# A change to a kernel

A Trainium2 kernel in Tile. Each change is traced through the code before it is run; then its result is given, and at the end why.

## The inputs

From the reference program:

~~~python
kernel_name = 'mk_adj_preln_d2_adj_512_cc55c8'
def setup_inputs(seed: int = 0):
    np.random.seed(seed)
    _w = jnp.asarray
    def _rec_inputs():
        import jax
        import jax.numpy as jnp
        _gk = jax.random.key(seed)
        x = -0.001547 + 1.001 * jax.random.normal(jax.random.fold_in(_gk, 1), (128, 128, 512), jnp.float32)
        _w = (1.0 + jnp.arange(128, dtype=jnp.float32)) ** -0.5
        _w = _w / _w.mean()
        _pij = jnp.clip(0.03125 * _w[:, None] * _w[None, :], 0.0, 1.0)
        _a = jax.random.uniform(jax.random.fold_in(_gk, 2), (128, 128)) < _pij
        _a = jnp.logical_or(_a, jnp.swapaxes(_a, -1, -2))
        _a = jnp.logical_or(_a, jnp.eye(128, dtype=bool))
        _af = _a.astype(jnp.float32)
        _af = _af * jax.random.uniform(jax.random.fold_in(_gk, 3), (128, 128), jnp.float32, 0.05, 0.237401)
        adj = _af
        return x, adj
    x, adj = _rec_inputs()
    def _L0_gnn_setup():
        import jax, jax.numpy as jnp
        import numpy as np
        key = jax.random.key(seed)
        k1, k2, k3, k4 = jax.random.split(key, 4)
        B, D, N = (4, 128, 512)
        scale = 1.0 / np.sqrt(2 * D)
        x = jax.random.normal(k1, (B, D, N), dtype=jnp.float32)
        W1 = jax.random.normal(k2, (D, D), dtype=jnp.float32) * scale
        W2 = jax.random.normal(k3, (D, D), dtype=jnp.float32) * scale
        b = jax.random.normal(k4, (D,), dtype=jnp.float32) * scale
        return {'x': x, 'W1': W1, 'W2': W2, 'b': b}
    _L0_gnn_all = _L0_gnn_setup()
    _L0_gnn_in = {k: v for k, v in _L0_gnn_all.items() if k in ('b', )}
    del _L0_gnn_all
    def _L1_gnn_setup():
        import jax, jax.numpy as jnp
        import numpy as np
        B, N, D = (4, 2048, 512)
        H, HD = (8, 64)
        key = jax.random.key(seed)
        ks = jax.random.split(key, 6)
        x = jax.random.normal(ks[0], (B, N, D), dtype=jnp.float32)
        adj = (jax.random.uniform(ks[1], (N, N)) < 0.1).astype(jnp.float32)
        adj = jnp.maximum(adj, jnp.eye(N, dtype=jnp.float32))
        s = 0.02
        Wq = jax.random.normal(ks[2], (D, H * HD), dtype=jnp.float32) * s
        Wk = jax.random.normal(ks[3], (D, H * HD), dtype=jnp.float32) * s
        Wv = jax.random.normal(ks[4], (D, H * HD), dtype=jnp.float32) * s
        bq = jnp.zeros((H * HD,), dtype=jnp.float32)
        bk = jnp.zeros((H * HD,), dtype=jnp.float32)
        bv = jnp.zeros((H * HD,), dtype=jnp.float32)
        return {'x': x, 'adj': adj, 'Wq': Wq, 'bq': bq, 'Wk': Wk, 'bk': bk, 'Wv': Wv, 'bv': bv}
    _L1_gnn_all = _L1_gnn_setup()
    _L1_gnn_in = {k: v for k, v in _L1_gnn_all.items() if k in ('Wq', 'bq', 'Wk', 'bk', 'Wv', 'bv', )}
    del _L1_gnn_all
    return {
        "x": x,
        "adj": adj,
        "L0_gnn_b": _L0_gnn_in["b"],
        "L1_gnn_Wq": _L1_gnn_in["Wq"],
        "L1_gnn_bq": _L1_gnn_in["bq"],
        "L1_gnn_Wk": _L1_gnn_in["Wk"],
        "L1_gnn_bk": _L1_gnn_in["bk"],
        "L1_gnn_Wv": _L1_gnn_in["Wv"],
        "L1_gnn_bv": _L1_gnn_in["bv"],
    }
~~~

## The kernel

This version passes the check below. Parts that the changes do not touch are left out, as marked.

~~~python
from contextlib import ExitStack
import concourse.bass as bass
import concourse.tile as tile
from concourse import mybir
from concourse.masks import make_identity
from concourse._compat import with_exitstack
F32 = mybir.dt.float32
I32 = mybir.dt.int32
AF = mybir.ActivationFunctionType
ALU = mybir.AluOpType
AX = mybir.AxisListType
PSUM = bass.MemoryType.PSUM
P = 128
G = 4
H, HD = 8, 64
HE = HD + 1
# ... lines 17 to 21 left out
def general(ctx, tc, x, b0_sb, bq_sb, bk_sb, bv_sb, w, W, adj_sb, adjT, ident, mhalf, out):
    nc = tc.nc
    for name in "qkv":
        nc.sync.dma_start(W[name], w[name].rearrange("(c p) f -> p c f", p=P))
    B, D, N = x.shape
    sb = ctx.enter_context(tc.tile_pool(name="gen", bufs=1))
    ps = ctx.enter_context(tc.tile_pool(name="gen_ps", bufs=1, space=PSUM))
    mask = sb.tile([P, D], F32, name="g_mask")
    nc.vector.tensor_scalar(mask, adj_sb, 0.0, -1e9, op0=ALU.is_equal, op1=ALU.mult)
    mask_h = mask.unsqueeze(1).to_broadcast([P, H, D])
    with tc.For_i(0, B) as b:
        xt = sb.tile([P, N], F32, name="g_x")
# ... lines 34 to 42 left out
        hn = sb.tile([P, N], F32, name="g_hn")
        nc.vector.tensor_scalar(hn, xt, mv[:, 0:1], 0.0, op0=ALU.subtract, op1=ALU.max)
        nc.scalar.activation(hn, hn, AF.Copy, scale=rstd)
        ph = ps.tile([P, NC, D], F32, name="g_ph")
        for c in range(NC):
            nc.tensor.transpose(ph[:, c, :], hn[:, c * P : (c + 1) * P], ident)
        hT = sb.tile([P, NC, D], F32, name="g_hT")
        nc.scalar.copy(hT, ph)
        pa = ps.tile([P, N], F32, name="g_pa")
# ... lines 52 to 55 left out
        nc.vector.tensor_scalar(c_sb, amax, b0_sb, 0.0, op0=ALU.add, op1=ALU.max)
        qkT = []
        for name, bias, scale in (("q", bq_sb, HD ** -0.5), ("k", bk_sb, 1.0)):
            t = sb.tile([P, NC, D], F32, name=f"g_{name}T")
            for f in range(NC):
                pp = ps.tile([P, D], F32, name="g_pp")
# ... lines 62 to 66 left out
                nc.vector.tensor_scalar(
                    t[:, f, :], pp, bias[:, f : f + 1], scale, op0=ALU.add, op1=ALU.mult
                )
            qkT.append(t)
        pv = ps.tile([P, N], F32, name="g_pa")
# ... lines 72 to 75 left out
        v = sb.tile([P, N], F32, name="g_v")
        nc.vector.tensor_add(v, pv, bv_sb)
        psc = ps.tile([P, 2, NC, D], F32, name="g_psc")
        for f in range(NC):
            for j in range(2):
                r = slice(j * HD, (j + 1) * HD)
# ... lines 82 to 84 left out
        w = sb.tile([P, H, D], F32, name="g_w")
        nc.vector.tensor_tensor(
            w, psc.rearrange("p j f d -> p (j f) d"), mask_h, op=ALU.add
# ... lines 88 to 91 left out
        for h in range(H):
            nc.scalar.activation(
                w[:, h, :], w[:, h, :], AF.Exp, bias=nmax[:, h : h + 1],
# ... lines 95 to 98 left out
        wT = sb.tile([P, H, D], F32, name="g_wT")
        for half in range(2):
            pw = ps.tile([P, NC, D], F32, name="g_ph")
# ... lines 102 to 104 left out
        pav = ps.tile([P, NC, 2, HD], F32, name="g_pav")
        for j in range(2):
            for f in range(NC):
                h = 2 * f + j
                nc.tensor.matmul(
                    pav[:, f, j, :], wT[:, j * NC + f, :], v[:, h * HD : (h + 1) * HD],
                    start=True, stop=True,
                )
        o = sb.tile([P, NC, 2, HD], F32, name="g_o")
        nc.vector.tensor_tensor(
            o, pav,
            rs.rearrange("p j f -> p f j").unsqueeze(3).to_broadcast([P, NC, 2, HD]),
            op=ALU.mult,
        )
        y = sb.tile([P, N], F32, name="g_y")
        nc.vector.scalar_tensor_tensor(
            y, xt, c_sb, o.rearrange("p f j d -> p (f j d)"), op0=ALU.add, op1=ALU.add
        )
        nc.sync.dma_start(out[bass.ds(b, 1)].rearrange("b p n -> p (b n)"), y)
@with_exitstack
def tile_adj_preln_d2(
    ctx: ExitStack,
    tc: tile.TileContext,
    x: bass.AP,
    adj: bass.AP,
    b0: bass.AP,
    wq: bass.AP,
    bq: bass.AP,
    wk: bass.AP,
    bk: bass.AP,
    wv: bass.AP,
    bv: bass.AP,
    out: bass.AP,
):
    nc = tc.nc
    B, D, N = x.shape
    NG = B // G
    T = G * D
    HT2 = T // 2
    const = ctx.enter_context(tc.tile_pool(name="const", bufs=1))
# ... lines 145 to 151 stand in the diff
    bv_sb = const.tile([P, N], F32, name="bv_sb")
    ident = const.tile([P, P], F32, name="ident")
    mhalf = const.tile([P, 1], F32, name="mhalf")
    adjT = const.tile([P, D], F32, name="adjT")
    live = const.tile([P, D], F32, name="live")
    RS = const.tile([P, B, H], F32, name="RS")
    ones = const.tile([P, 1], F32, name="ones")
    flag = const.tile([1, 1], I32, name="flag")
    V = const.tile([P, G, H, HE], F32, name="v")
    def fast(ctx):
        xpool = ctx.enter_context(tc.tile_pool(name="xpool", bufs=7))
        proj = ctx.enter_context(tc.tile_pool(name="proj", bufs=2))
        one = ctx.enter_context(tc.tile_pool(name="one", bufs=1))
        work = ctx.enter_context(tc.tile_pool(name="work", bufs=4))
        tmp = ctx.enter_context(tc.tile_pool(name="tmp", bufs=2))
        stat = ctx.enter_context(tc.tile_pool(name="stat", bufs=6))
        ps = ctx.enter_context(tc.tile_pool(name="ps", bufs=1, space=PSUM))
        CNT, w_of, O = [], {}, {}
        X, HN, TB, HT, HB, H2, QT, KT, C, AMAX, WA, RSTD, NMR, PR = ({} for _ in range(14))
        def bank(k):
            return ps.tile([P, 512], F32, name=f"bk{k}")
        def x_of(b):
            return X[b // 2][:, b % 2, :]
        def load(p):
            X[p] = xpool.tile([P, 2, N], F32, name="xp")
            nc.sync.dma_start(X[p], x[2 * p : 2 * p + 2].rearrange("b p n -> p b n"))
        def load_w(eng, name, h):
            src = dict(q=wq, k=wk, v=wv)[name]
            eng.dma_start(
                W[name][:, 2 * h : 2 * h + 2, :],
                src[2 * h * P : (2 * h + 2) * P].rearrange("(c p) f -> p c f", p=P),
            )
        nc.vector.memset(mhalf, -0.5)
        nc.scalar.dma_start(adj_sb, adj)
        for p in range(2):
            X[p] = xpool.tile([P, 2, N], F32, name="xp")
        for i in range(G):
            nc.sync.dma_start(x_of(i), x[i])
        nc.scalar.activation(live[:, 0:1], mhalf, AF.Copy)
        for name in "qkv":
            for h in range(2):
                load_w(nc.sync, name, h)
        nc.gpsimd.dma_start(b0_sb, b0.rearrange("(p o) -> p o", o=1))
        nc.gpsimd.dma_start(bq_sb, bq.rearrange("(c p) -> p c", p=P), allow_slow_non_contiguous=True)
        nc.gpsimd.dma_start(bk_sb, bk.rearrange("(c p) -> p c", p=P), allow_slow_non_contiguous=True)
        nc.gpsimd.dma_start(bv_sb, bv.rearrange("(o f) -> o f", o=1).to_broadcast([P, N]))
        for p in range(2, 5):
# ... lines 199 to 201 left out
        nc.gpsimd.memset(V[:, :, :, HD:HE], 1.0)
        pt = bank(0)
        nc.tensor.transpose(pt[:, :D], adj_sb, ident)
        nc.scalar.copy(adjT, pt[:, :D])
        live_h = live.unsqueeze(1).to_broadcast([P, NC, D])
        def norm(m):
            g, i = divmod(m, G)
            if i == 0:
                HT[g] = proj.tile([P, G, NC, D], F32, name="hT")
                AMAX[g] = stat.tile([P, G], F32, name="amax")
                C[g] = stat.tile([P, G], F32, name="c")
            if m < G:
                if m == 0:
                    O[0] = one.tile([P, G, N], F32, name="o")
                HN[m] = O[0][:, m]
            else:
                HN[m] = work.tile([P, N], F32, name="hn", bufs=3)
# ... lines 219 to 228 left out
        def norm_act(m):
            HN[m] = work.tile([P, N], F32, name="hn", bufs=3)
            neg = stat.tile([P, 1], F32, name="neg", bufs=2)
            sq = stat.tile([P, 1], F32, name="sq", bufs=2)
            nc.scalar.activation(HN[m], x_of(m), AF.Copy, scale=-1.0 / N, accum_out=neg)
            nc.scalar.activation(HN[m], x_of(m), AF.Square, bias=neg, accum_out=sq)
            ve = stat.tile([P, 1], F32, name="ve")
            nc.gpsimd.tensor_scalar(ve, sq, 1.0 / N, EPS, op0=ALU.mult, op1=ALU.add)
# ... lines 237 to 240 left out
        def norm_end(m, bv=True):
            nc.scalar.activation(HN[m], x_of(m), AF.Relu, scale=RSTD[m], bias=NMR[m])
            if m >= G and bv:
                add_bv(m)
        def add_bv(m):
            x_m = x_of(m)
            nc.gpsimd.tensor_tensor(x_m, x_m, bv_sb, op=ALU.add)
        def blocks(m):
            g, i = divmod(m, G)
# ... lines 250 to 254 left out
        def move(m):
            g, i = divmod(m, G)
# ... lines 257 to 263 left out
        def transposes(m):
            g, i = divmod(m, G)
            ph = bank(3 + i % 2).rearrange("p (c d) -> p c d", c=NC)
            for c in range(NC):
                nc.tensor.transpose(ph[:, c], HN[m][:, c * P : (c + 1) * P], ident)
            nc.scalar.copy(HT[g][:, i], ph)
        def adjacency(m):
            g, i = divmod(m, G)
            pa = bank(7 if g > 0 else 5 + i % 2)
            nc.tensor.matmul(pa, adjT, HN[m], start=True, stop=True)
            nc.vector.reduce_max(AMAX[g][:, i : i + 1], pa, axis=AX.X)
            if i == G - 1:
                nc.vector.tensor_scalar(C[g], AMAX[g], b0_sb, 0.0, op0=ALU.add, op1=ALU.max)
        def h_quarters(g):
            if g in HB:
                return
            t = HT[g]
            t1 = t[:, 2:4, 0:2]
            if g == 0:
                t1 = one.tile([P, 4, D], F32, name="h23").rearrange("p (t c) d -> p t c d", t=2)
            HB[g] = dict(
                t1=t1,
                b11=t[:, 0:2, 0:2], b12=t[:, 2:4, 0:2], b21=t[:, 0:2, 2:4], b22=t[:, 2:4, 2:4]
            )
        def h_sum(g, k):
            o, a, b = ("t3 b22 b12", "t1 b12 b11", "t2 b22 t1", "t4 b21 t2")[k].split()
            h_quarters(g)
            if o != "t1":
                HB[g][o] = one.tile([P, 2, 2, D], F32, name=f"hs{k}")
# ... lines 293 to 300 stand in the diff
                (t[:, 3], b[:, 1, 0], t[:, 2]),
            ):
                nc.gpsimd.tensor_tensor(o, x, y, op=ALU.subtract)
# ... lines 304 to 314 stand in the diff
                    (s[2], s[0], ALU.subtract, a[:, 0, 0]),
                    (s[1], a[:, 0, 0], ALU.subtract, a[:, 1, 0]),
                    (s[3], a[:, 0, 1], ALU.subtract, s[2]),
                ):
                    eng.tensor_tensor(o, x, y, op=op)
        def weight_sum(eng, n, k):
            if k == 0:
                w = W[n]
                WA[n] = dict(
                    a11=w[:, 0:2, 0:HT2], a21=w[:, 0:2, HT2:N],
                    a12=w[:, 2:4, 0:HT2], a22=w[:, 2:4, HT2:N],
                    **{f"s{j + 1}": WS[n][:, j] for j in range(4)},
                )
            o, a, op, b = ("s1 a21 + a22", "s2 s1 - a11", "s3 a11 - a21", "s4 a12 - s2")[k].split()
            eng.tensor_tensor(
                WA[n][o], WA[n][a], WA[n][b], op=ALU.add if op == "+" else ALU.subtract
            )
        def weight_sums(eng, n):
            for k in range(4):
                weight_sum(eng, n, k)
# ... lines 335 to 346 stand in the diff
                o = (QT if self.n == "q" else KT)[self.g]
# ... lines 348 to 368 stand in the diff
                if self.n == "v":
                    nc.scalar.copy(out, self.view(bank))
                    return
                bias = bq_sb if self.n == "q" else bk_sb
                for r in range(2):
                    nc.scalar.activation(
# ... lines 375 to 525 stand in the diff
            h = HT[0][:, 2 * t : 2 * t + 2]
            pq = bank(2 * t + f).rearrange("p (r n) -> p r n", r=2)
            for r in range(2):
                for c in range(NC):
                    nc.tensor.matmul(
                        pq[:, r, :], W["q"][:, c, (2 * f + r) * P : (2 * f + r + 1) * P],
                        h[:, :, c], start=r == 0 and c == 0, stop=r == 1 and c == NC - 1,
                        skip_group_check=True,
                    )
            for r in range(2):
                k = 2 * f + r
                nc.scalar.activation(
                    QT[0][:, k, t * HT2 : (t + 1) * HT2], pq[:, r], AF.Identity,
                    bias=bq_sb[:, k : k + 1],
                )
        def spare_tile():
            t = proj.tile([P, NQ, 2, NC, Q], F32, name="tb")
            return t.rearrange("p a i c r -> p (a i c r)")
        def scores(g):
            for i in range(G):
                psc = [bank(2 * i + j).rearrange("p (f d) -> p f d", f=NC) for j in range(2)]
                for f in range(NC):
                    for j in range(2):
                        r = slice(j * HD, (j + 1) * HD)
                        nc.tensor.matmul(
                            psc[j][:, f, :],
                            KT[g][r, f, i * D : (i + 1) * D],
                            QT[g][r, f, i * D : (i + 1) * D],
                            start=True, stop=True,
                        )
                w = w_of[g * G + i] = work.tile([P, 2, NC, D], F32, name="w")
                for j in range(2):
                    nc.scalar.activation(w[:, j], psc[j], AF.Exp, scale=HD ** -0.5)
        def mask(eng, b, j):
            w = w_of[b]
            eng.tensor_tensor(w[:, j], w[:, j], live_h, op=ALU.mult)
        def apply(g, n_last=G):
            o = O[g] = one.tile([P, G, N], F32, name="o")
            parts = []
            for i in range(G):
                b = g * G + i
                w = w_of.pop(b)
                if i % n_last == 0:
                    last = bank(7 if i == 0 else 0)
                main = bank(3 + i)
                for h in range(H):
                    pav, c = (main, h * HE) if h < H - 1 else (last, i % n_last * HE)
                    for k in range(2):
                        r = slice(k * HD, (k + 1) * HD)
# ... lines 575 to 578 left out
                parts.append((
                    main[:, 0 : 7 * HE].rearrange("p (h e) -> p h e", e=HE),
                    RS[:, b, 0:7],
                    o[:, i, 0 : 7 * HD].rearrange("p (h d) -> p h d", d=HD),
                ))
                if i % n_last == n_last - 1:
                    i0 = i + 1 - n_last
                    parts.append((
                        last[:, 0 : n_last * HE].rearrange("p (i e) -> p i e", e=HE),
                        RS[:, b + 1 - n_last : b + 1, 7],
                        o[:, i0 : i + 1, 7 * HD : N],
                    ))
            for po, rs, oo in parts:
                nc.vector.reciprocal(rs, po[:, :, HD])
                nc.vector.tensor_tensor(
                    oo, po[:, :, 0:HD],
                    rs.unsqueeze(2).to_broadcast([P, rs.shape[1], HD]), op=ALU.mult,
                )
        def add_c(b):
            x_b = x_of(b)
            nc.scalar.activation(x_b, x_b, AF.Identity, bias=C[b // G][:, b % G : b % G + 1])
        def residual(b, eng=nc.vector):
            y = O[b // G][:, b % G]
            eng.tensor_tensor(y, x_of(b), y, op=ALU.add)
            nc.sync.dma_start(out[b], y)
        def count(b0, b1):
            r = RS[:, b0:b1].rearrange("p b h -> p (b h)")
            ok = (spare_tile() if b0 == 0 else live)[:, 0 : (b1 - b0) * H]
            cnt = const.tile([P, 1], F32, name=f"cnt{len(CNT)}")
            CNT.append(cnt)
            nc.vector.tensor_single_scalar(ok, r, SUM_LO, op=ALU.is_ge)
            nc.vector.scalar_tensor_tensor(
                ok, r, SUM_HI, ok, op0=ALU.is_le, op1=ALU.mult, accum_out=cnt
            )
        def next_norms(m):
            return {
                0: [(norm_end, m, False), (norm_end, m + 1, False)],
                1: [(blocks, m)], 2: [(blocks, m + 1)],
                4: [(adjacency, m)], 5: [(move, m + 1)], 7: [(adjacency, m + 1), (norm_act, m + 2)],
                8: [(norm_end, m + 2), (add_bv, m), (add_bv, m + 1)],
                13: [(norm_act, m + 3)], 14: [(norm_end, m + 3)], 16: [(adjacency, m + 2)],
            }
        with tc.manual_schedule():
            for m in range(G):
                norm(m)
                if m < 2:
                    norm_end(m)
            transposes(0)
            transposes(1)
            norm_end(2)
            norm_end(3)
            nc.vector.tensor_single_scalar(live, adjT, 0.0, op=ALU.not_equal)
            adjacency(0)
            adjacency(1)
            transposes(2)
            transposes(3)
            weight_sums(nc.gpsimd, "v")
            plain_q(0, 0)
            weight_sums(nc.vector, "k")
            for k in range(4):
                h_sum(0, k)
            adjacency(2)
            norm(G)
            norm_end(G)
            plain_q(0, 1)
            norm(G + 1)
            norm_end(G + 1)
            adjacency(3)
            plain_q(1, 0)
            blocks(G)
            blocks(G + 1)
            move(G + 1)
            plain_q(1, 1)
            k = Products(0, "k")
            more = {
                0: [(adjacency, G), (norm, G + 2), (norm_end, G + 2)],
                1: [(norm, G + 3), (norm_end, G + 3), (blocks, G + 2)],
                2: [(adjacency, G + 1)], 3: [(blocks, G + 3), (move, G + 3)],
                4: [(adjacency, G + 2)], 5: [(adjacency, G + 3)],
            }
            for s, p in enumerate((k.p1, k.p6, k.p2, k.p7, k.p5, k.p4, k.p3)):
                p()
                for f, m in more.get(s, ()):
                    f(m)
            weight_sums(nc.gpsimd, "q")
            weight_blocks(nc.gpsimd, "q")
            for g in range(NG):
                b = g * G
# ... lines 667 to 687 stand in the diff
                m = b + 2 * G
                if g + 1 < NG:
                    if g > 0:
                        blocks(m - 2)
                        blocks(m - 1)
                        move(m - 1)
                        for i in range(G):
                            residual(b - G + i, nc.gpsimd)
                    if m < B:
                        norm(m)
                        norm(m + 1)
                    else:
                        count(0, b)
# ... lines 701 to 711 stand in the diff
                            for what in l:
                                add(s, *what)
                    for k, s in enumerate((8, 9, 9, 10, 10, 13, 14, 15)):
                        add(s, mask, nc.gpsimd, b + k // 2, k % 2)
                    if g + 2 < NG:
                        add(0, load, 2 * g + 5)
                    if g + 3 < NG:
                        add(8, load, 2 * g + 6)
                else:
                    for k, s in enumerate((0, 0, 0, 0, 2, 2, 3, 4)):
                        add(s, mask, nc.vector, b + k // 2, k % 2)
                    for i, s in enumerate((0, 0, 0, 1)):
                        add(s, residual, b - G + i)
# ... lines 725 to 734 stand in the diff
                    for p in ps_:
                        p()
                    for f, *args in todo[s]:
                        f(*args)
            g = NG - 1
            apply(g, 2)
            count(B - 2 * G, B)
            for i in range(G):
                residual(g * G + i, nc.gpsimd if i < 2 else nc.vector)
            pc = bank(1)
            for k in range(2):
                nc.tensor.matmul(pc[0:1, 0:1], CNT[k], ones, start=k == 0, stop=k == 1)
            nc.scalar.copy(flag, pc[0:1, 0:1])
    with ExitStack() as c:
        fast(c)
    n_ok = nc.values_load(flag[0:1, 0:1])
    with tc.If(n_ok != B * D * H):
        with ExitStack() as c:
            w = dict(q=wq, k=wk, v=wv)
            general(c, tc, x, b0_sb, bq_sb, bk_sb, bv_sb, w, W, adj_sb, adjT, ident, mhalf, out)
_INS = [
    "x", "adj", "L0_gnn_b", "L1_gnn_Wq", "L1_gnn_bq", "L1_gnn_Wk", "L1_gnn_bk",
    "L1_gnn_Wv", "L1_gnn_bv",
]
_OUTS = [((128, 128, 512), "float32")]
def kernel(**inputs):
    import numpy as _np
    import concourse.bacc as _bacc
# ... lines 763 to 767 left out
    for name in _INS:
        a = _np.ascontiguousarray(inputs[name])
        arrays[f"in_{name}_dram"] = a
        args.append(nc.dram_tensor(f"in_{name}_dram", a.shape, _mybir.dt.from_np(a.dtype), kind="ExternalInput").ap())
    for i, (shape, dtype) in enumerate(_OUTS):
        dt = _mybir.dt.from_np(_np.dtype(dtype))
        args.append(nc.dram_tensor(f"out_{i}_dram", shape, dt, kind="ExternalOutput").ap())
# ... lines 775 to 779 left out
~~~

## The check

Each version is built for the chip and then run in the instruction-level simulator with its race detector on. The run must end, and the outputs must be finite and agree with the reference within bounds. A version can fail by a data race, a semaphore race, a deadlock, NaN or inf, wrong values, a read of memory that it has not written, or a refusal by the build. The simulator fills memory that was never written with NaN and refuses most reads of bytes that still belong to an earlier tile. Tile gives a tile its slot at its first write; tiles of one tag take their slots in the order in which the code first writes them, while other ready work may be reordered; a deadlock over slots is found when the kernel is built.

## Change 1, to the kernel above

~~~diff
--- before.py
+++ after.py
@@ -145,7 +145,9 @@
     adj_sb = const.tile([P, D], F32, name="adj_sb")
     W = {n: const.tile([P, NC, N], F32, name=f"w{n}_sb") for n in "qkv"}
     WS = {n: const.tile([P, 4, 2, N // 2], F32, name=f"s{n}_sb") for n in "qkv"}
-    WB = {n: const.tile([P, 3, 4, P], F32, name=f"ss{n}_sb") for n in "qkv"}
+    WB = {
+        n: const.tile([P, 4 if n == "v" else 3, 4, P], F32, name=f"ss{n}_sb") for n in "qkv"
+    }
     b0_sb = const.tile([P, 1], F32, name="b0_sb")
     bq_sb = const.tile([P, NC], F32, name="bq_sb")
     bk_sb = const.tile([P, NC], F32, name="bk_sb")
@@ -293,8 +295,9 @@
             nc.vector.tensor_sub(HB[g][o], HB[g][a], HB[g][b])
         def h_blocks(g, k):
             h_quarters(g)
-            b = HB[g]["t4 b22 b21 t1".split()[k]].rearrange("p t c d -> p c t d")
-            t = H2[g, k] = one.tile([P, 4, D], F32, name=f"h2{k}")
+            b = HB[g]["t4 b22 b21 t1 t3".split()[k]].rearrange("p t c d -> p c t d")
+            t = one.tile([P, 4, D], F32, name=f"h2{k}")
+            H2[g, k] = [t[:, e] for e in range(4)]
             for o, x, y in (
                 (t[:, 0:2], b[:, :, 1], b[:, 0]),
                 (t[:, 2], b[:, 1, 1], t[:, 0]),
@@ -304,11 +307,15 @@
         def w_blocks(n, k):
             if k < 3:
                 return [WB[n][:, k, e] for e in range(4)]
-            a = WA[n]["a21"]
-            return [a[:, e // 2, e % 2 * P : (e % 2 + 1) * P] for e in range(4)]
-        def weight_blocks(eng, n, ks=(3, 2, 0, 1)):
+            if k == 3:
+                a = WA[n]["a21"]
+                return [a[:, e // 2, e % 2 * P : (e % 2 + 1) * P] for e in range(4)]
+            if n == "v":
+                return [WB[n][:, 3, e] for e in range(4)]
+            return [WA[n][a][:, 0, P : 2 * P] for a in "a22 s4 a12 s1".split()]
+        def weight_blocks(eng, n, ks=(3, 2, 0, 1, 4)):
             for k in ks:
-                a = WA[n]["a22 s4 a12 s1".split()[k]].rearrange("p c (o f) -> p o c f", o=2)
+                a = WA[n]["a22 s4 a12 s1 s3".split()[k]].rearrange("p c (o f) -> p o c f", o=2)
                 s = w_blocks(n, k)
                 for o, x, op, y in (
                     (s[0], a[:, 1, 0], ALU.add, a[:, 1, 1]),
@@ -335,12 +342,15 @@
         class Products:
             def __init__(self, g, n):
                 self.g, self.n = g, n
-                self.fifth = False
+                self.run, self.five = {}, {}
                 self.k0 = 3 if n == "q" else 0
                 if n == "q":
                     QT[g] = one.tile([P, NC, T], F32, name="qT")
                 elif n == "k":
                     KT[g] = one.tile([P, NC, T], F32, name="kT")
+                o_t = "(o d) -> p {} o t d" if n == "v" else "(t d) -> p {} o t d"
+                r = "t" if n == "v" else "o"
+                self.bk = lambda x: x.rearrange(f"p {r} " + o_t.format(""), d=D)
             def dst(self, f, t):
                 if self.n == "v":
                     return V[:, 2 * t : 2 * t + 2, 4 * f : 4 * f + 4, 0:HD]
@@ -348,21 +358,18 @@
                 return o[:, 2 * f : 2 * f + 2, t * HT2 : (t + 1) * HT2]
             def view(self, ap):
                 return ap.rearrange("p r (h d) -> p r h d", d=HD) if self.n == "v" else ap
-            def mm(self, bank, a, b, first=False, between=None):
+            def mm(self, bank, a, b, first=False, parts=range(4)):
                 a, b = WA[self.n][a], HB[self.g][b]
-                for r in range(2):
-                    if r == 1 and between is not None:
-                        between()
-                    for c in range(2):
-                        if self.n == "v":
-                            lhs, rhs = b[:, r, c], a[:, c]
-                        else:
-                            lhs, rhs = a[:, c, r * P : (r + 1) * P], b[:, :, c]
-                        nc.tensor.matmul(
-                            bank[:, r, :], lhs, rhs,
-                            start=first and r == 0 and c == 0, stop=r == 1 and c == 1,
-                            skip_group_check=True,
-                        )
+                for i in parts:
+                    r, c = divmod(i, 2)
+                    if self.n == "v":
+                        lhs, rhs = b[:, r, c], a[:, c]
+                    else:
+                        lhs, rhs = a[:, c, r * P : (r + 1) * P], b[:, :, c]
+                    nc.tensor.matmul(
+                        bank[:, r, :], lhs, rhs, start=first and i == 0, stop=i == 3,
+                        skip_group_check=True,
+                    )
             def bank(self, k):
                 return bank(self.k0 + k).rearrange("p (r n) -> p r n", r=2)
             def biased(self, out, bank, f):
@@ -375,151 +382,160 @@
                         out[:, r], bank[:, r], AF.Identity,
                         bias=bias[:, 2 * f + r : 2 * f + r + 1],
                     )
-            def add(self, out, bank, more):
-                nc.vector.tensor_tensor(out, self.view(bank), self.view(more), op=ALU.add)
+            def more(self, to, what):
+                nc.vector.tensor_tensor(to, to, what, op=ALU.add)
             def p1(self):
                 self.a = self.bank(0)
                 self.mm(self.a, "a11", "b11", True)
-                self.pf = tmp.tile([P, 2, HT2], F32, name="p1a", bufs=1)
-                nc.scalar.copy(self.pf, self.a)
-                self.u = tmp.tile([P, 2, 2, HT2], F32, name="u")
+                self.u = tmp.tile([P, 3, 2, HT2], F32, name="u", bufs=1)
+                nc.scalar.copy(self.u[:, 0], self.a)
                 if self.n == "v":
-                    nc.scalar.copy(self.u[:, 0], self.a)
+                    nc.scalar.copy(self.u[:, 1], self.a)
                 else:
-                    self.biased(self.u[:, 0], self.a, 1)
+                    self.biased(self.u[:, 1], self.a, 1)
             def add_pf(self, out, bank, f):
                 if self.n == "v":
-                    nc.vector.tensor_tensor(out, bank, self.pf, op=ALU.add)
+                    nc.vector.tensor_tensor(out, bank, self.u[:, 0], op=ALU.add)
                     return
                 bias = bq_sb if self.n == "q" else bk_sb
                 for r in range(2):
                     nc.vector.scalar_tensor_tensor(
-                        out[:, r], bank[:, r], bias[:, 2 * f + r : 2 * f + r + 1], self.pf[:, r],
-                        op0=ALU.add, op1=ALU.add,
+                        out[:, r], bank[:, r], bias[:, 2 * f + r : 2 * f + r + 1],
+                        self.u[:, 0, r], op0=ALU.add, op1=ALU.add,
                     )
+            def add(self, out, bank, more):
+                nc.vector.tensor_tensor(out, self.view(bank), self.view(more), op=ALU.add)
+            def p6a(self, parts=range(4)):
+                if 0 in parts:
+                    self.b = self.bank(1)
+                self.mm(self.b, "s2", "t2", True, parts)
+            def end6(self):
+                self.add_pf(self.u[:, 2], self.b, 0)
             def p6(self):
-                self.b = self.bank(1)
-                if self.fifth:
-                    self.mm(self.b, "s2", "t2", True, self.p5t)
-                else:
-                    self.mm(self.b, "s2", "t2", True)
-                    self.add_pf(self.u[:, 1], self.b, 0)
-            def p5s(self):
-                self.fifth = True
-                self.block_views()
-                self.c = self.bank(2)
-                self.scr = bank(6).rearrange("p (m k d) -> p m k d", m=2, k=2)
-                self.run = self.scr[:, 1, 0]
-                c = self.bk(self.c)
-                self.block(self.run, 3, 1)
-                self.block(c[:, 1, 1], 3, 5, start=True)
-                pf = self.bk(self.pf)
-                self.more(pf[:, 0, 0], self.run)
-                self.more(pf[:, 0, 1], c[:, 1, 1])
-            def p5t(self):
-                self.block(self.run, 3, 6)
-                self.more(self.bk(self.pf)[:, 0, 1], self.run)
-            def p5u(self):
-                self.block(self.run, 3, 7)
-                to = self.bk(self.pf)[:, 1]
-                self.more(to, self.run.unsqueeze(1).to_broadcast(to.shape))
-                self.add_pf(self.u[:, 1], self.b, 0)
+                self.p6a()
+                self.end6()
             def p2(self):
                 self.mm(self.a, "a12", "b21")
+                self.end2()
+            def end2(self):
                 self.biased(self.dst(0, 0), self.a, 0)
             def p7(self):
-                self.mm(self.b, "s3", "t3", between=self.p2b if self.fifth else None)
-                self.u3 = tmp.tile([P, 2, HT2], F32, name="u3", bufs=1)
-                self.add_pf(self.u3, self.b, 1)
-            def hb(self, k):
-                return HB[self.g]["t4 b22 b21 t1".split()[k]].rearrange("p t c d -> p c t d")
-            def block_views(self):
-                self.wa = [
-                    WA[self.n][k].rearrange("p c (o f) -> p o c f", o=2)
-                    for k in ("a22", "s4", "a12", "s1")
-                ]
-                self.s = [w_blocks(self.n, k) for k in range(4)]
-                o_t = "(o d) -> p {} o t d" if self.n == "v" else "(t d) -> p {} o t d"
-                r = "t" if self.n == "v" else "o"
-                self.ub = self.u.rearrange(f"p k {r} " + o_t.format("k"), d=D)
-                self.bk = lambda x: x.rearrange(f"p {r} " + o_t.format(""), d=D)
+                self.mm(self.b, "s3", "t3")
+                self.end7()
+            def end7(self):
+                self.add_pf(self.u[:, 0], self.b, 1)
+            def p5(self):
+                self.c = self.bank(2)
+                self.mm(self.c, "s1", "t1", True)
+                self.end5()
+            def end5(self):
+                self.add(self.dst(1, 1), self.c, self.u[:, 0])
+            def p4(self):
+                self.mm(self.b, "a22", "t4")
+                self.end4()
+            def end4(self):
+                self.add(self.dst(1, 0), self.b, self.u[:, 1])
+            def p3(self):
+                self.mm(self.c, "s4", "b22")
+                self.end3()
+            def end3(self):
+                self.add(self.dst(0, 1), self.c, self.u[:, 2])
+            def parts_of(self, k):
+                i = {4: 0, 3: 1, 2: 2, 5: 3, 7: 4}[k]
+                a = WA[self.n]["a22 s4 a12 s1 s3".split()[i]].rearrange("p c (o f) -> p o c f", o=2)
+                b = HB[self.g]["t4 b22 b21 t1 t3".split()[i]].rearrange("p t c d -> p c t d")
+                return a, b, w_blocks(self.n, i), H2[self.g, i]
             def block_mm(self, out, w, h, start=False):
                 lhs, rhs = (h, w) if self.n == "v" else (w, h)
                 nc.tensor.matmul(out, lhs, rhs, start=start, stop=True, skip_group_check=True)
-            def blocks_in(self, bank, k):
-                a, b, s, t = self.wa[k], self.hb(k), self.s[k], H2[self.g, k]
-                self.block_mm(bank[:, 0, 0], a[:, 0, 1], b[:, 1, 0])
-                self.block_mm(bank[:, 0, 1], s[3], b[:, 1, 1])
-                self.block_mm(bank[:, 1, 0], a[:, 1, 1], t[:, 3])
-            def block(self, out, k, m, start=False):
-                if m == 1:
-                    self.block_mm(out, self.wa[k][:, 0, 0], self.hb(k)[:, 0, 0], start=k != 1)
+            def inner(self, k):
+                x = self.bk({5: self.c, 3: self.c, 7: self.b, 4: self.b, 2: self.a}[k])
+                a, b, s, t = self.parts_of(k)
+                self.block_mm(x[:, 0, 0], a[:, 0, 1], b[:, 1, 0])
+                self.block_mm(x[:, 0, 1], s[3], b[:, 1, 1])
+                self.block_mm(x[:, 1, 0], a[:, 1, 1], t[3])
+            def sums(self, k):
+                if k == 5:
+                    self.c = self.bank(2)
+                    return self.scr[:, 1, 0], self.bk(self.c)[:, 1, 1]
+                if k in (3, 4):
+                    return self.scr[:, 0, 4 - k], self.scr[:, 1, 4 - k]
+                return self.x[:, k // 7, 0], self.x[:, k // 7, 1]
+            def first(self, k, start=False):
+                if k == 5:
+                    self.scr = bank(6).rearrange("p (m k d) -> p m k d", m=2, k=2)
+                if k == 7:
+                    x = bank(2 if self.n == "q" else 5)
+                    self.x = x.rearrange("p (k m d) -> p k m d", k=2, m=2)
+                a, b, s, t = self.parts_of(k)
+                self.run[k], self.five[k] = self.sums(k)
+                self.block_mm(self.run[k], a[:, 0, 0], b[:, 0, 0], start)
+                self.block_mm(self.five[k], s[0], t[0], k == 5)
+            def sixth(self, k):
+                a, b, s, t = self.parts_of(k)
+                self.block_mm(self.run[k], s[2], t[2])
+            def seventh(self, k):
+                a, b, s, t = self.parts_of(k)
+                self.block_mm(self.run[k], s[1], t[1])
+            def more(self, to, what):
+                while len(what.shape) < len(to.shape):
+                    what = what.unsqueeze(1)
+                nc.vector.tensor_tensor(to, to, what.to_broadcast(to.shape), op=ALU.add)
+            def to(self, k, o, t):
+                o_t = "(o d) -> p {} o t d" if self.n == "v" else "(t d) -> p {} o t d"
+                r = "t" if self.n == "v" else "o"
+                if k == 2:
+                    d = self.dst(0, 0)
+                    if self.n == "v":
+                        return d.rearrange("p t (o h) d -> p o t h d", o=2)[:, o, t]
+                    return d.rearrange("p o (t d) -> p o t d", t=2)[:, o, t]
+                if k == 5:
+                    return self.bk(self.u[:, 0])[:, o, t]
+                u = self.u[:, 0:2] if k == 7 else self.u[:, 1:3]
+                return u.rearrange(f"p k {r} " + o_t.format("k"), d=D)[:, :, o, t]
+            def add_blocks(self, k, o, t, m):
+                if k == 4:
+                    what = self.scr[:, 1 if m == 5 else 0]
+                    for i in range(2):
+                        for j in range(2):
+                            if (o == i or o == slice(0, 2)) and (t == j or t == slice(0, 2)):
+                                to = self.to(4, i, j)
+                                nc.vector.tensor_tensor(to, to, what, op=ALU.add)
+                    return
+                what = self.five[k] if m == 5 else self.run[k]
+                if self.n == "v" and k == 2:
+                    what = what.rearrange("p (h d) -> p h d", d=HD)
+                self.more(self.to(k, o, t), what)
+            def first_to(self, k):
+                self.add_blocks(k, 0, 0, 1)
+                if k == 5:
+                    self.add_blocks(k, 0, 1, 5)
                 else:
-                    e = {5: 0, 6: 2, 7: 1}[m]
-                    self.block_mm(out, self.s[k][e], H2[self.g, k][:, e], start=start)
-            def more(self, to, what):
-                nc.vector.tensor_tensor(to, to, what, op=ALU.add)
-            def more2(self, o, t, what):
-                d = self.dst(0, 0)
-                if self.n == "v":
-                    d = d.rearrange("p t (o h) d -> p o t h d", o=2)
-                    what = what.rearrange("p (h d) -> p h d", d=HD)
-                else:
-                    d = d.rearrange("p o (t d) -> p o t d", t=2)
-                to = d[:, o, t]
-                if len(to.shape) > len(what.shape):
-                    what = what.unsqueeze(1).to_broadcast(to.shape)
-                self.more(to, what)
-            def p2a(self):
-                x = bank(2 if self.n == "q" else 5)
-                self.sum2, five = x[:, 0:D], x[:, D : 2 * D]
-                self.block(self.sum2, 2, 1)
-                self.block(five, 2, 5)
-                self.blocks_in(self.bk(self.a), 2)
-                self.biased(self.dst(0, 0), self.a, 0)
-                self.more2(0, 0, self.sum2)
-                self.more2(slice(0, 2), 1, five)
-            def p2b(self):
-                self.block(self.sum2, 2, 6)
-                self.more2(0, 1, self.sum2)
-            def p2c(self):
-                self.block(self.sum2, 2, 7)
-                self.more2(1, slice(0, 2), self.sum2)
-            def p43a(self):
-                for m in (1, 5):
-                    for k in range(2):
-                        self.block(self.scr[:, m // 5, k], k, m)
-                self.more(self.ub[:, :, 0, 0], self.scr[:, 0])
-                for o in range(2):
-                    self.more(self.ub[:, :, o, 1], self.scr[:, 1])
-            def p5(self):
-                if self.fifth:
-                    self.blocks_in(self.bk(self.c), 3)
-                else:
-                    self.c = self.bank(2)
-                    self.mm(self.c, "s1", "t1", True)
-                self.add(self.dst(1, 1), self.c, self.u3)
-            def p43b(self):
-                for k in range(2):
-                    self.block(self.scr[:, 0, k], k, 6)
-                self.more(self.ub[:, :, 0, 1], self.scr[:, 0])
-                for k, x in enumerate((self.b, self.c)):
-                    self.blocks_in(self.bk(x), k)
-                for k in range(2):
-                    self.block(self.scr[:, 0, k], k, 7)
-            def p43c(self):
-                for i in range(2):
-                    self.more(self.ub[:, :, 1, i], self.scr[:, 0])
-            def end4(self):
-                self.add(self.dst(1, 0), self.b, self.u[:, 0])
-            def end3(self):
-                self.add(self.dst(0, 1), self.c, self.u[:, 1])
-            def p4(self):
-                self.mm(self.b, "a22", "t4")
-                self.add(self.dst(1, 0), self.b, self.u[:, 0])
-            def p3(self):
-                self.mm(self.c, "s4", "b22")
-                self.add(self.dst(0, 1), self.c, self.u[:, 1])
+                    self.add_blocks(k, slice(0, 2), 1, 5)
+            def sixth_to(self, k):
+                self.add_blocks(k, 0, 1, 6)
+            def seventh_to(self, k):
+                self.add_blocks(k, 1, slice(0, 2), 7)
+        def steps(p, tail):
+            t = tail + [lambda: None] * 8
+            return [
+                [t[0], p.p1],
+                [call(p.first, 5, True), call(p.first_to, 5), t[1], call(p.p6a, (0, 1)), call(p.sixth, 5),
+                 call(p.sixth_to, 5), call(p.p6a, (2,)), call(p.seventh, 5), call(p.seventh_to, 5),
+                 call(p.p6a, (3,)), p.end6],
+                [call(p.first, 7, True), call(p.first, 2), call(p.first_to, 7),
+                 call(p.inner, 2), p.end2, call(p.first_to, 2), call(p.sixth, 7), call(p.sixth_to, 7)],
+                [call(p.first, 4, True), call(p.seventh, 7), call(p.seventh_to, 7), call(p.first, 3), call(p.inner, 7),
+                 p.end7, call(p.first_to, 4)],
+                [call(p.sixth, 2), call(p.sixth_to, 2), call(p.inner, 5), p.end5, call(p.seventh, 2),
+                 call(p.seventh_to, 2)],
+                [call(p.sixth, 4), call(p.sixth, 3), call(p.sixth_to, 4), call(p.inner, 4), call(p.inner, 3),
+                 call(p.seventh, 4), call(p.seventh, 3), call(p.seventh_to, 4)],
+            ]
+        def later(p):
+            return [p.end4, p.end3]
+        def call(m, *a):
+            return lambda: m(*a)
         def plain_q(t, f):
             if t == 0 and f == 0:
                 QT[0] = one.tile([P, NC, T], F32, name="qT")
@@ -667,21 +683,18 @@
                 if g > 0:
                     apply(g - 1)
                 scores(g)
-                part = []
+                part, tail = [], []
                 for p in [Products(g, "v")] + [Products(g + 1, n) for n in "qk" if g + 1 < NG]:
                     if p.n == "v" and g in (0, NG - 1):
-                        part += [[p.p1], [p.p6], [p.p2], [p.p7], [p.p5], [p.p4, p.p3]]
-                    else:
                         part += [
-                            [p.p1, p.p5s], [p.p6, p.p5u], [p.p2a], [p.p43a, p.p7], [p.p5, p.p2c],
-                            [p.p43b, p.p43c, p.end4, p.end3],
+                            [p.p1], [p.p6], [p.p2], [p.p7], [p.p5], [p.p4, p.p3],
                         ]
-                        if p.n == "v":
-                            part[5] = [p.p43b]
-                            late = [p.p43c, p.end4, p.end3]
-                if 0 < g < NG - 1:
-                    part[6] = [late[1]] + part[6] + [late[2]]
-                    part[7].insert(1, lambda: h_sum(g + 1, 3))
+                        continue
+                    part += steps(p, tail)
+                    tail = later(p)
+                    if p.n == "k":
+                        part[-1] += tail
+                        tail = []
                 todo = {s: [] for s in range(len(part))}
                 def add(s, *what):
                     todo[s].append(what)
@@ -701,11 +714,8 @@
                     if 0 < g < NG - 1:
                         add(0, adjacency, m - 1)
                     for k, s in enumerate((5, 5, 5, 6) if g > 0 else (4, 4, 4, 5)):
-                        if 0 < g and k == 2:
-                            add(s, late[0])
-                        if k < 3 or g == 0:
-                            add(s, h_sum, g + 1, k)
-                    for k, s in ((2, 4), (3, 5), (1, 5), (0, 7)):
+                        add(s, h_sum, g + 1, k)
+                    for k, s in ((2, 4), (3, 5), (4, 5), (1, 6), (0, 7)):
                         add(s, h_blocks, g + 1, k)
                     if g + 2 < NG:
                         for s, l in next_norms(m).items():
@@ -725,10 +735,10 @@
                 for i in range(G):
                     add((2, 5, 9, 15)[i] if g + 1 < NG else i + 1, add_c, b + i)
                 if g == 0:
-                    for s, k in enumerate((3, 2, 0, 1)):
+                    for s, k in enumerate((3, 2, 0, 1, 4)):
                         add(s, weight_blocks, nc.vector, "k", (k,))
                     add(4, weight_blocks, nc.gpsimd, "v", (3, 2))
-                    add(15, weight_blocks, nc.gpsimd, "v", (0, 1))
+                    add(15, weight_blocks, nc.gpsimd, "v", (0, 1, 4))
                     for i in range(G):
                         add(15, add_bv, i)
                 for s, ps_ in enumerate(part):
~~~

### Trace

1. Hunks in order.
 - `WB`: the "v" tile grows from 3 to 4 slabs.
 - `h_blocks`: a fifth operand `t3`, so tag `h24` is new; `H2` now holds lists.
 - `w_blocks`/`weight_blocks`: a fifth set from `s3`. For "v" it lands in `WB[n][:, 3]`, otherwise in columns `P:2P`, row chunk 0, of `a22 s4 a12 s1`.
 - `Products`: `mm` takes `parts`. `p1a`, `u` and `u3` become one tile `u` `[P, 3, 2, HT2]` with `bufs=1` in `tmp`. New `first/sixth/seventh/inner/add_blocks`, with scratch in bank 6 and in bank 2 (q) or 5 (k, v).
 - `steps`/`later`: `end4` and `end3` of one product are delayed into the next one.
 - Loop: `part` is built from `steps`, the `h_sum` and `h_blocks` slots move, and the `weight_blocks` calls gain set 4.

2. Space. HT2 = 256, since T = 4·128 = 512. Before, `tmp` held `p1a` 2048 B, `u` 2 × 4096 B and `u3` 2048 B, 12288 B per partition. Now `u` takes 3·2·256·4 = 6144 B. `WB["v"]` grows by 4·128·4 = 2048 B and `h24` adds 2048 B. The net change is −2048 B, so space is not a new problem.

3. Does the fifth weight set destroy live weights? For q and k it writes `WA[n][a][:, 0, P:2P]`, which in the `p o c f` view is block `a[:, 1, 0]`. `inner` reads `a[:, 0, 1]` and `a[:, 1, 1]`, `first` reads `a[:, 0, 0]`. Only `weight_blocks` reads `a[:, 1, 0]`, and set 4 comes last in `(3, 2, 0, 1, 4)`. The whole-matrix products that need the full blocks are `plain_q` and group 0's "k", both issued earlier. "v" at `NG - 1` runs whole again, but its set 4 has its own slab `WB["v"][:, 3]`. Closed by `if n == "v": return [WB[n][:, 3, e] ...]`.

4. Order of `h_sum` and `h_blocks`. For middle g, `t3`, `t1`, `t2` are rewritten after part 5 and `t4` after part 6. The last v readers are `inner(7)` in part 3 (`t3`), `inner(5)` in part 4 (`t1`), `p6a` in part 1 (`t2`) and `inner(4)` in part 5 (`t4`). `h_blocks` 4 is queued at 5 behind `h_sum` 0, and 0 at 7 behind `h_sum` 3 at 6. Product q first needs index 3 in part 7, indices 4 and 2 in part 8, and 0 and 1 in part 9. All are written by then.

5. PSUM bits. The Trainium skill's PSUM page says that a starting matmul clears a bank's written-bits and that later matmuls overwrite where a bit is clear. `first(5, True)` starts bank 6 for `run`, and `five` starts bank `c` through `k == 5`. `first(7, True)` starts bank `x`; its `five` and both blocks of `first(2)` are other columns with clear bits, so they overwrite. `first(4, True)` clears bank 6 again, after `seventh_to(5)` has read it; `scr[:, 1, 0]`, reused as `five` of 4, is then overwritten. `first(3)` takes the other columns. The accumulations hold.

6. Banks against the delayed ends. v's `c` is bank 2 and q's `x` is bank 2, but `end3` of v is `t[1]` in q's second step while `first(7)` is in its third. For q then k, q's `c` is bank 5 (`k0` = 3) and k's `x` is bank 5, with the same gap. No cycle over these banks.

7. Same question for `u`. `later(p)` returns `[p.end4, p.end3]`, and
 `self.add(self.dst(0, 1), self.c, self.u[:, 2])` is the delayed read of the old product's `u`. The new product's `p1` makes
 `self.u = tmp.tile([P, 3, 2, HT2], F32, name="u", bufs=1)` and writes it with `nc.scalar.copy(self.u[:, 0], self.a)`.
 One tag, one slot: that ScalarE copy must await the release of the previous `u`, which depends on all its accessors, `end3` included.

8. First trip, g = 0. "v" is plain, filling parts 0 to 5, without `tail`. Its own `u` is last read in part 5 by `p3`, before q's `p1` in part 6. q fills parts 6 to 11 with an empty tail, after which `tail = later(p)` is q's `[end4, end3]`. k fills parts 12 to 17 with that tail:
 - part 12: `[t[0], p.p1]`, which is q's `end4`, then k's `p1`;
 - part 13: `call(p.first, 5, True), call(p.first_to, 5), t[1]`, where `t[1]` is q's `end3`.
 `end4` precedes the new write, but `end3` follows it in the code by a whole part.

9. Could the VectorE still reach `end3` while ScalarE waits? Before it on VectorE stands k's `first_to(5)`: `add_blocks(5, 0, 0, 1)` calls `self.more(self.to(5, 0, 0), ...)`, and `to` for 5 gives `self.bk(self.u[:, 0])[:, o, t]`. That is k's own `u[:, 0]`, read and rewritten in place. It needs k's ScalarE copy in `p1`. The cycle:
 - ScalarE copy into k's `u[:, 0]` waits for q's `u` to be released;
 - release waits for q's `end3` on VectorE;
 - `end3` stands in the VectorE queue behind k's `first_to(5)`;
 - `first_to(5)` waits for the ScalarE copy.
 The Trainium skill's PSUM page gives ScalarE and VectorE strict FIFO queues, so an issued `first_to` blocks `end3`.

10. Can the scheduler put `end3` earlier? `end3` is ready once bank 5 and `u[:, 2]` are complete, so a free reordering could break the cycle. The loop that emits the parts runs under `with tc.manual_schedule():`, whose name and use in this kernel indicate that the written order is kept. The code interleaves single VectorE adds between PE pieces by hand, which fits that. In the old version the delayed `end3` also followed the next `p1`, but `u` had the pool's two buffers, so the next product took the other slot. The old `p1a` had one buffer, yet its last reader came before the product ended, and the delayed ends did not touch it. The change removes just the second slot that the delay needs.

11. Remaining places. Middle groups repeat the cycle twice: v into q and q into k. `more` is defined twice in the class; the later definition wins and handles broadcast. `end7` updates `u[:, 0]` in place on VectorE with equal patterns and only one PSUM operand. `add_blocks(4)` adds a `[P, D]` scratch block to `[P, D]` views. Nothing there fails sooner.

12. Forecast: the slot wait on `u` closes on itself at group 0, when k's `p1` follows q's unfinished product. It is fixed by the written order, before any value is computed, so the build should report a deadlock. The one uncertainty is whether the manual schedule lets ready VectorE work move ahead.

Verdict before the run: it deadlocks (chance of passing: 7 in 100).

### Result

The version deadlocked.

~~~text
DeadlockException: Deadlock detected!
Tile u_770 (needed by I-771, InstTensorCopy from kernel.py::391) is waiting for a slot of tag 'u' (without tag= or offset=, a tile's tag is its name) of pool 'tmp' (bufs=1); all of that tag's slots are held by u_658.
If the tiles on a line above must be live at the same time, raise bufs= for their tag or give some of them another tag.
  line 785, in kernel: with _tile.TileContext(nc) as tc:
~~~

## Trying a fix

Step 9 found it: `u_770`, needed by ScalarE copy `I-771` (line 391), waits for `u_658`, the only slot of tag `u` in `tmp` (bufs=1). Both delayed readers must precede `p1`; a second buffer would exceed the passing version's space by 4096 B.

~~~diff
--- before.py
+++ after.py
@@ -520,6 +520,6 @@
             t = tail + [lambda: None] * 8
             return [
-                [t[0], p.p1],
-                [call(p.first, 5, True), call(p.first_to, 5), t[1], call(p.p6a, (0, 1)), call(p.sixth, 5),
+                [t[0], t[1], p.p1],
+                [call(p.first, 5, True), call(p.first_to, 5), call(p.p6a, (0, 1)), call(p.sixth, 5),
                  call(p.sixth_to, 5), call(p.p6a, (2,)), call(p.seventh, 5), call(p.seventh_to, 5),
                  call(p.p6a, (3,)), p.end6],
~~~

With `end4` and `end3` ahead of `p1`, every reader of the old `u` precedes the new write on both hand-overs, v to q and q to k. Both read finished banks, so neither needs the new product. No tile grows, and banks are freed earlier than before. The remaining risk is a wrong block sum or a left-out bank use that the deadlock hid; the block terms recount correctly, so passing is likely. Chance of passing: 86 in 100.

The patched version passed the check.

The run confirms that writing `end3` before `p1` removes the slot cycle and that the results agree; the patched version was not run on a chip. It cures the fault, with one slot kept, and gives up placing `end3` behind `first_to`. "Both delayed readers must precede `p1`" is too strong for `end3`; `end4` already preceded it. By the reasoning of step 9, `end3` need only stand ahead of `first_to(5)`, the first VectorE work that needs the new `u`. Slab 2 in a tile of its own could also leave `end3` at its place, since `end6` is its first writer, but `to` would then have to split its view `self.u[:, 1:3]`. Neither form was run.

## Why change 1 failed

A tile's slot is free for the next tile of its tag only after the old tile's last use. With one slot and the written order kept, as under `manual_schedule`, a delayed read therefore cannot stand on its engine behind work that needs the new tile's first write. The rule comes from Tile's slot allocation, which counts whole tiles, so it holds although `end3` reads only slab 2 and `p1` writes slabs 0 and 1. Before the change, `u` had the pool's two slots, and the delayed ends did not read the single-slot `p1a`.

On a chip. The build stops while the instructions are being ordered, so no program exists and nothing reaches a chip.

The trace in hindsight. The forecast was right. Steps 7 to 9 decided it, and they hold.

Step 11 is false in "adds a `[P, D]` scratch block to `[P, D]` views": `self.scr[:, 1 if m == 5 else 0]` keeps k and d, and `to(4, i, j)` keeps the two slabs `u[:, 1:3]`, so both are `[P, 2, D]`. The shapes still agree. Step 4 is wrong on `t1`: for a middle g, `h_sum(g + 1, 1)` writes into group g + 1's own `HT` tile (`t1 = t[:, 2:4, 0:2]`), so it does not rewrite the `t1` that v reads; the order found there still holds.

The space sum of step 2 recounts.

Step 10 guessed, from its name and use, that `manual_schedule` keeps the written order; the result agrees with that. The failing build could not test the accumulation and bank findings of steps 5 and 6. The patched version leaves the matmuls as they are and passed, which agrees with both; only `end3` comes earlier there than step 6 describes.

To carry over. When, with the written order kept, a product's last reads are put off into the next product and the tile's tag has too few buffers to hold both tiles at once, check that every delayed read is written before the next tile's first write, or at least not behind work that needs it.
